# A change to a kernel

A Trainium2 kernel in raw Bass. Each change is traced through the code before it is run; then its result is given, and at the end why.

## The kernel

This version passes the check below. Parts that the changes do not touch are left out, as marked.

~~~python
import itertools
from contextlib import ExitStack
import numpy as np
import concourse.bass as bass
from concourse import mybir
F32 = mybir.dt.float32
F16 = mybir.dt.float16
BF16 = mybir.dt.bfloat16
I32 = mybir.dt.int32
ALU = mybir.AluOpType
ACT = mybir.ActivationFunctionType
AX = mybir.AxisListType
ds = bass.ds
P = 128
B, S, D = 4, 512, 256
# ... lines 16 to 20 left out
HD = DH + DR
HALF = DR // 2
ATT_SCALE = float(HD) ** -0.5
# ... lines 24 to 34 left out
class Tensors:
    def __init__(self, nc, ctx, stage):
        self.nc, self.ctx, self.stage, self.sems = nc, ctx, stage, []
    def sb(self, name, shape, dt=F32):
        return self.ctx.enter_context(self.nc.sbuf_tensor(f"{self.stage}_{name}", shape, dt))
# ... lines 40 to 43 left out
        at = self.nc.sbuf_base + (-self.nc.sbuf_base) % 32
# ... lines 45 to 48 left out
    def sem(self, name):
        self.sems.append(self.ctx.enter_context(self.nc.semaphore(f"{self.stage}_{name}")))
        return self.sems[-1]
# ... lines 52 to 54 left out
    def clear(self):
        numbers = sorted(s.num for s in self.sems)
        with self.nc.Block() as block:
            @block.gpsimd
            def _(pool):
                start = numbers[0]
                for at, n in enumerate(numbers):
# ... lines 62 to 64 left out
def wait_alone(eng, sem, value, passed):
    eng.wait_ge(sem, value)
    eng.sem_inc(passed, 1)
class Chain:
    def __init__(self, eng, sem, passed=None):
        self.eng, self.sem, self.passed, self.base, self.n = eng, sem, passed, 0, 0
    def __call__(self, ins):
        self.n += 1
        ins.then_inc(self.sem, 1)
        if self.passed is None:
            self.eng.wait_ge(self.sem, self.base + self.n)
        else:
            wait_alone(self.eng, self.sem, self.base + self.n, self.passed)
# ... lines 78 to 84 left out
class SplitWeights:
    def __init__(self, t, parts):
        self.parts = parts
        self.staged = [t.sb(f"staged{i}", list(high.shape)) for i, (_, high, _) in enumerate(parts)]
# ... lines 89 to 95 left out
    def scalar(self, act, g):
        for i in self.split_at(g):
            act.wait_ge(self.loaded[i], 16)
            act.activation(whole(self.parts[i][1]), whole(self.staged[i]), ACT.Copy).then_inc(self.high_ready, 1)
# ... lines 100 to 106 left out
def layer_norm_stage(nc, stage, X, XTh, XTl, identf, make_alongside):
    G = NT // TB
    with ExitStack() as ctx:
# ... lines 110 to 114 left out
        bank = t.banks()
# ... lines 116 to 162 left out
        def _(act):
# ... lines 164 to 166 left out
            def normalise(g):
# ... lines 168 to 170 left out
                for i in range(1, TB):
                    n = g * TB + i
                    last = act.activation(ring[:, g % 2, i, :], X[:, n, :], ACT.Identity, scale=rs[:, n:n + 1], bias=shift[:, n:n + 1])
                last.then_inc(norm_act, 1)
            def copy_turned(g):
                for k in range(KD):
                    act.wait_ge(xpose_ready, g * KD + k + 1)
                    act.activation(XTh[:, k, tok(g)], bank[g % 2 * KD + k][:, :], ACT.Copy).then_inc(high_ready, 1)
# ... lines 179 to 194 left out
                if g >= 2:
                    pe.wait_ge(low_ready, KD * (g - 1))
                for k in range(KD):
                    for i in range(TB):
                        ins = pe.transpose(bank[g % 2 * KD + k][:, i * P:(i + 1) * P], ring[:, g % 2, i, k * P:(k + 1) * P],
                                           identf[:, :])
                    ins.then_inc(xpose_ready, 1)
        @block.sync
        def _(sp):
            alongside.sync(sp)
        @block.gpsimd
        def _(pool):
            alongside.gpsimd(pool)
def constants_stage(nc, x, cos, sin, X, identf, identb, upper_neg, cosT, sinT):
    with ExitStack() as ctx:
        t = Tensors(nc, ctx, "const")
        loaded, cleared, made = t.sem("loaded"), t.sem("cleared"), t.sem("made")
        block = t.block()
        @block.sync
        def _(sp):
            sp.dma_start(X[:, :, :], x.rearrange("b (t p) d -> p (b t) d", p=P)).then_inc(loaded, 16)
            sp.dma_start(cosT[:, :], cos).then_inc(loaded, 16)
            sp.dma_start(sinT[:, :], sin).then_inc(loaded, 16)
            sp.wait_ge(loaded, 48)
        @block.gpsimd
        def _(pool):
            pool.memset(identf[:, :], 0.0).then_inc(cleared, 1)
            pool.memset(upper_neg[:, :], 0.0).then_inc(cleared, 1)
            pool.wait_ge(cleared, 2)
            pool.affine_select(out=identf[:, :], in_=identf[:, :], compare_op=ALU.not_equal, fill=1.0, base=0,
                               pattern=[[-1, P]], channel_multiplier=1).then_inc(made, 1)
            pool.affine_select(out=upper_neg[:, :], in_=upper_neg[:, :], compare_op=ALU.is_ge, fill=-1e30, base=0,
                               pattern=[[-1, P]], channel_multiplier=1).then_inc(made, 1)
            pool.wait_ge(made, 2)
            pool.tensor_copy(identb[:, :], identf[:, :]).then_inc(made, 1)
            pool.wait_ge(made, 3)
def attention_stage(nc, X, XTh, XTl, weights, identf, identb, upper_neg, cosT, sinT, ffn_w, split_w, nope, xn_rows):
    (wrh, wrl), (wxh, wxl), (wuh, wul), (woh, wol) = weights
    QN_AT, LAT_AT, KR_AT = 0, NH * DH, NH * DH + LAT
    NG, NPR = B * NH, B * NH // 2
    QK = DR + 3 * DH
    with ExitStack() as ctx:
        t = Tensors(nc, ctx, "att")
        Q, KB = t.sb("Q", [P, NH, 2, S], F16), t.sb("KB", [P, NH, S], F16)
# ... lines 239 to 244 stand in the diff
        vh, vl = v[:, :, :, :, 0, :], v[:, :, :, :, 1, :]
        both = t.sb("both", [P, TB, DH])
        prob = t.sb("prob", [P, 2, 10 * P])
        pth, ptl = t.sb("pth", [P, 2, 10 * P], F16), t.sb("ptl", [P, 2, 10 * P], F16)
        nmax = t.sb("nmax", [P, 2, TB])
        rinv = t.sb("rinv", [P, TB])
        O = t.sb("O", [P, 2, TB, D])
        oTh, oTl = t.sb("oTh", [P, KD, S], F16), t.sb("oTl", [P, KD, S], F16)
        zeros = t.sb("zeros", [1, D])
        piece, halves = t.sb("piece", [P, 2, PIECE]), t.sb("halves", [P, 2, 2, PIECE], F16)
        bank = t.banks()
        sem = t.sem
# ... lines 257 to 262 stand in the diff
        pT_ready, pT_high, pT_low = sem("pT_ready"), sem("pT_high"), sem("pT_low")
        out_ready, inverted, out_copied = sem("out_ready"), sem("inverted"), sem("out_copied")
        passed, zeros_made, rows_cleared, ones_made = sem("passed"), sem("zeros_made"), sem("rows_cleared"), sem("ones_made")
        piece_in, piece_out = [[sem(f"piece_{what}{i}") for i in range(2)] for what in ("in", "out")]
        nope_out, nope_in = {n: sem(f"{n}_out") for n in ("qn", "kn")}, [sem(f"nope_in{i}") for i in range(2)]
        piece_high, piece_low = sem("piece_high"), sem("piece_low")
        block = t.block()
        units = [(2, [(3, 0)]), (3, [(2, 0)]), (4, [(1, 0), (0, 2 * P)])]
        p_at = {3: 0, 2: 4 * P, 1: 7 * P, 0: 9 * P}
        chunks = [(0, 4 * P), (4 * P, 3 * P), (7 * P, 3 * P)]
        START = [("qn", 0), ("lat", 0), ("kn", 0), ("kr", 0), ("pair", 0), ("pair", 1), ("v", 0)]
        def job_at(g):
            b, h = divmod(g, NH)
            if h % 2 == 0:
                pr = g // 2 + 2
                return ("pair", pr) if pr < NPR else None
            name = {1: "oT", 3: "op", 5: "lat", 7: "qn", 9: "kn", 11: "kr", 13: "v"}.get(h)
            n = b - 1 if h < 5 else b + 1
            return (name, n) if name and 0 <= n < B else None
        done = START + [job_at(g) for g in range(NG) if job_at(g)] + [("oT", B - 1), ("op", B - 1)]
        nth = {job: n for n, job in enumerate(done)}
        nth_second = {job: n for n, job in enumerate(j for j in done if j[0] != "lat")}
        ropes = [j for j in done if j[0] in ("pair", "kr")]
        turn = {job: n for n, job in enumerate(ropes)}
        def wait_drained(eng, job):
            eng.wait_ge(first_drained, nth[job] + 1)
            if job in nth_second:
                eng.wait_ge(second_drained, nth_second[job] + 1)
        def moved_by(pr):
            return 16 * 4 * (pr // 2 + 1)
        HALF_IN = 16 * 7
        @block.sync
        def _(sp):
            sp.wait_ge(zeros_made, 1)
            sp.dma_start(xn_rows[0:1, :], zeros[:, :]).then_inc(rows_cleared, 16)
            def load(n):
                e, q = divmod(n, PIECES)
                sp.dma_start(piece[:, n % 2, :], ffn_w[e, q, :, :]).then_inc(piece_in[n % 2], 16)
            def store(n):
                e, q = divmod(n, PIECES)
                sp.wait_ge(piece_low, n + 1)
                sp.dma_start(split_w[e, :, :].rearrange("p (x n) -> p x n", x=2)[:, :, q * PIECE:(q + 1) * PIECE],
                             halves[:, n % 2, :, :]).then_inc(piece_out[n % 2], 16)
            def put_nope(job):
# ... lines 307 to 310 left out
                for x, part in enumerate((qnh, qnl) if what == "qn" else (knh, knl)):
                    sp.dma_start(nope[what == "kn", x, :, :].rearrange("(t p) n -> p t n", p=P), part[:, :, :]).then_inc(nope_out[what], 16)
            def get_nope(job, half):
# ... lines 314 to 318 left out
                for r, x in enumerate((0, 0, 1) if what == "qn" else (0, 1, 0)):
                    rows = slice(DR + r * DH, DR + (r + 1) * DH)
                    to = Q[rows, heads, 1, :] if what == "qn" else KB[rows, heads, :]
                    sp.dma_start(to, nope[what == "kn", x, half * P:(half + 1) * P, :].rearrange("(h d) n -> d h n", d=DH)
                                 ).then_inc(nope_in[half], 16)
            def get_keys(b, half):
                heads = slice(half * NH // 2, (half + 1) * NH // 2)
                sp.wait_ge(rope_low, turn["kr", b] + 1)
                sp.dma_start(KB[0:DR, heads, :], krl[:, :].unsqueeze(1).broadcast_to([DR, NH // 2, S])).then_inc(nope_in[half], 16)
            def assemble(pr):
# ... lines 329 to 331 left out
                sp.wait_ge(rope_high, turn["pair", pr] + 1)
                for x in range(2):
                    rows = slice(x * DR, (x + 1) * DR)
                    sp.dma_start(Q[0:DR, 2 * p + x, :, :], pair[rows, pr % 2, 0, :].unsqueeze(1).broadcast_to([DR, 2, S])
                                 ).then_inc(moved[pr % 2], 16)
                sp.wait_ge(rope_low, turn["pair", pr] + 1)
                for x in range(2):
                    rows = slice(x * DR, (x + 1) * DR)
                    sp.dma_start(Q[DR:2 * DR, 2 * p + x, 0, :], pair[rows, pr % 2, 1, :]).then_inc(moved[pr % 2], 16)
# ... lines 341 to 358 left out
                if b + 1 < B:
                    if h == 9:
                        put_nope(("qn", b + 1))
                    if h == 11:
                        put_nope(("kn", b + 1))
                        get_nope(("qn", b + 1), 0)
                    if h == 13:
                        get_keys(b + 1, 0)
                        get_nope(("kn", b + 1), 0)
                if g % 2:
                    n = g // 2
                    store(n)
                    if n + 2 < NE * PIECES:
                        load(n + 2)
            for i in range(2):
                sp.wait_ge(piece_out[i], 16 * (NE * PIECES // 2))
            sp.wait_ge(rows_cleared, 16)
        @block.tensor
        def _(pe):
            def project(out, wh, wl, at, width, b):
                tok = slice(b * S, (b + 1) * S)
                for k in range(KD):
                    ins = product3(pe, out, (wh[:, k, at:at + width], wl[:, k, at:at + width]), (XTh[:, k, tok], XTl[:, k, tok]),
                                   k == 0, k == KD - 1)
                return ins
            def values(x):
                for i in (2 * x, 2 * x + 1):
                    ins = product3(pe, bank[x][:, (i % 2) * D:(i % 2 + 1) * D],
                                   (ckh[:, i * P:(i + 1) * P], ckl[:, i * P:(i + 1) * P]), (wuh[:, D:], wul[:, D:]), True, True)
                return ins
            def turn_output(b, k):
                for i in range(TB):
                    ins = pe.transpose(bank[k][:, i * P:(i + 1) * P], O[:, b % 2, i, k * P:(k + 1) * P], identf[:, :])
                return ins
            def project_output(x):
                for i in (2 * x, 2 * x + 1):
                    for k in range(KD):
                        tok = slice(i * P, (i + 1) * P)
                        ins = product3(pe, bank[x][:, (i % 2) * D:(i % 2 + 1) * D], (oTh[:, k, tok], oTl[:, k, tok]),
                                       (woh[:, k, :], wol[:, k, :]), k == 0, k == KD - 1)
                return ins
            def keys(x):
                return product3(pe, bank[x][:, :], (wuh[:, x * P:(x + 1) * P], wul[:, x * P:(x + 1) * P]),
                                (ckh[:, :], ckl[:, :]), True, True)
            def turn_half(job):
                at = turn[job] % 2
# ... lines 405 to 410 stand in the diff
                if what in ("kn", "v"):
                    wait_drained(pe, ("lat", n))
                if what == "oT":
                    pe.wait_ge(out_copied, (n + 1) * NH)
                if what == "op":
                    wait_drained(pe, ("oT", n))
            def first_half(job):
                if job is None:
                    return
                what, n = job
# ... lines 421 to 426 stand in the diff
                    ins = project(bank[0][:, :], wxh, wxl, KR_AT, P, n)
                elif what == "lat":
                    ins = project(bank[0][0:LAT, :], wxh, wxl, LAT_AT, LAT, n)
                elif what == "qn":
                    ins = project(bank[0][:, :], wxh, wxl, QN_AT, P, n)
                elif what == "kn":
                    ins = keys(0)
                elif what == "v":
                    ins = values(0)
                elif what == "oT":
                    ins = turn_output(n, 0)
                else:
                    ins = project_output(0)
                ins.then_inc(first_ready, 1)
            def second_half(job):
                if job is None or job[0] == "lat":
                    return
                what, n = job
                wait_inputs(job)
                if nth_second[job]:
                    pe.wait_ge(second_drained, nth_second[job])
                if what in ("pair", "kr"):
                    ins = turn_half(job)
                elif what == "qn":
                    ins = project(bank[1][:, :], wxh, wxl, QN_AT + P, P, n)
                elif what == "kn":
                    ins = keys(1)
                elif what == "v":
                    ins = values(1)
                elif what == "oT":
                    ins = turn_output(n, 1)
                else:
                    ins = project_output(1)
                ins.then_inc(second_ready, 1)
            def scores(g, u):
                b, h = divmod(g, NH)
                if u == 0 and g % 2 == 0:
                    pe.wait_ge(moved[g // 2 % 2], moved_by(g // 2))
                    pe.wait_ge(rope_high, turn["kr", b] + 1)
                    pe.wait_ge(nope_in[h // (NH // 2)], HALF_IN * (b + 1))
                if g >= 1:
                    pe.wait_ge(prob_ready, 3 * (g - 1) + u + 1)
                bk, tiles = units[u]
                for i, at in tiles:
# ... lines 471 to 497 left out
                        pe.matmul(bank[7][:, out_at:out_at + 2 * (DH + 1)], pth[:, g % 2, at:at + P],
                                  v[:, b % 2, j, h, :, :].rearrange("p x d -> p (x d)"), start=j == 0, stop=False)
                        ins = pe.matmul(bank[7][:, out_at:out_at + DH + 1], ptl[:, g % 2, at:at + P], v[:, b % 2, j, h, 0, :],
                                        start=False, stop=j == i)
                ins.then_inc(out_ready, 1)
            first_half(START[0])
            for job, following in zip(START, START[1:] + [None]):
                first_half(following)
                second_half(job)
            for u in range(3):
                scores(0, u)
            for g in range(NG):
                job, more = job_at(g), g + 1 < NG
                transpose_probs(g, 0)
                transpose_probs(g, 1)
                if more:
                    scores(g + 1, 0)
                first_half(job)
                if g >= 1:
                    weigh_values(g - 1)
                if more:
                    scores(g + 1, 1)
                transpose_probs(g, 2)
                if more:
                    scores(g + 1, 2)
                second_half(job)
            weigh_values(NG - 1)
            for job in (("oT", B - 1), ("op", B - 1)):
                first_half(job)
                second_half(job)
        @block.scalar
        def _(act):
            def probs(g, u):
                bk, tiles = units[u]
                act.wait_ge(max_ready, 3 * g + u + 1)
                for i, at in tiles:
                    n = (i + 1) * P
                    ins = act.activation(prob[:, g % 2, p_at[i]:p_at[i] + n], bank[bk][:, at:at + n], ACT.Exp,
                                         bias=nmax[:, g % 2, i:i + 1])
                ins.then_inc(prob_ready, 1)
            def high_probs(g, c):
                at, n = chunks[c]
                act.wait_ge(pT_ready, 3 * g + c + 1)
                act.activation(pth[:, g % 2, at:at + n], bank[5 + (3 * g + c) % 2][:, 0:n], ACT.Copy).then_inc(pT_high, 1)
# ... lines 542 to 549 stand in the diff
                if x == 0:
                    act.wait_ge(first_ready, nth[job] + 1)
                else:
                    act.wait_ge(second_ready, nth_second[job] + 1)
                if what in ("qn", "kn") and n:
                    act.wait_ge(nope_out[what], 32 * n)
                if what == "lat":
                    act.activation(ckh[:, :], bank[0][0:LAT, :], ACT.Copy).then_inc(lat_high, 1)
                elif what == "qn":
                    act.activation(qnh[:, x, :], bank[x][:, :], ACT.Copy).then_inc(qn_high, 1)
                elif what == "kn":
                    act.activation(knh[:, x, :], bank[x][:, :], ACT.Copy, scale=ATT_SCALE).then_inc(kn_high, 1)
                elif what == "v":
                    act.activation(vh[:, n % 2, 2 * x:2 * x + 2, :, 0:DH],
# ... lines 564 to 569 stand in the diff
                act.wait_ge(second_ready, nth_second[job] + 1)
                if what == "kr":
                    ins = act.activation(KA[:, n % 2, :], bank[1][:, :], ACT.Copy)
                else:
                    if n >= 2:
                        act.wait_ge(moved[n % 2], moved_by(n - 2))
                    ins = act.activation(pair[:, n % 2, 0, :], bank[1][:, :], ACT.Copy)
                ins.then_inc(rope_high, 1)
                if r >= 2:
                    act.wait_ge(rope_low, r - 1)
                act.activation(rope[:, r % 2, :], bank[1][:, :], ACT.Copy).then_inc(second_drained, 1)
            for job in START:
                high_half(job, 0)
                high_half(job, 1)
            probs(0, 0)
            probs(0, 1)
            for g in range(NG):
                job, last, more = job_at(g), job_at(g - 1) if g else None, g + 1 < NG
                high_probs(g, 0)
                probs(g, 2)
                if last:
                    high_half(last, 1)
                high_probs(g, 1)
                if more:
                    probs(g + 1, 0)
                if job:
                    high_half(job, 0)
                high_probs(g, 2)
                if more:
                    probs(g + 1, 1)
            for x in range(2):
                high_half(("oT", B - 1), x)
        @block.vector
        def _(dve):
            halves_of = lambda a: a[:, :].rearrange("p (b x r) -> p b x r", x=2, r=HALF)
            for x in range(2):
                dve.tensor_scalar(halves_of(swap)[:, :, x, :], halves_of(identf)[:, :, 1 - x, :], -1.0, None, ALU.mult).then_inc(swap_made, 1)
            dve.memset(zeros[:, :], 0.0).then_inc(zeros_made, 1)
            dve.memset(vh[:, :, :, :, DH:DH + 1], 1.0).then_inc(ones_made, 1)
            dve.memset(vl[:, :, :, :, DH:DH + 1], 0.0).then_inc(ones_made, 1)
            def maxima(g, u):
                bk, tiles = units[u]
                dve.wait_ge(score_ready, 3 * g + u + 1)
                for i, at in tiles:
                    ins = dve.tensor_reduce(nmax[:, g % 2, i:i + 1], bank[bk][:, at:at + (i + 1) * P], AX.X, ALU.max,
                                            negate=True)
                ins.then_inc(max_ready, 1)
            def low_probs(g, c):
                at, n = chunks[c]
                dve.wait_ge(pT_high, 3 * g + c + 1)
                dve.tensor_tensor(ptl[:, g % 2, at:at + n], bank[5 + (3 * g + c) % 2][:, 0:n], pth[:, g % 2, at:at + n],
                                  ALU.subtract).then_inc(pT_low, 1)
            def outputs(g):
                at = g % 2 * 2 * P
                return bank[7][:, at:at + TB * 2 * (DH + 1)].rearrange("p (i x d) -> p i x d", x=2, d=DH + 1)
            def invert_sums(g):
                dve.wait_ge(out_ready, g + 1)
                dve.reciprocal(rinv[:, :].unsqueeze(2), outputs(g)[:, :, 0, DH:DH + 1]).then_inc(inverted, 1)
                dve.tensor_copy(both[:, :, :], outputs(g)[:, :, 1, 0:DH]).then_inc(inverted, 1)
                dve.wait_ge(inverted, 3 * g + 2)
                dve.tensor_tensor(both[:, :, :], outputs(g)[:, :, 0, 0:DH], both[:, :, :], ALU.add).then_inc(inverted, 1)
            def normalise(g):
                b, h = divmod(g, NH)
                dve.wait_ge(inverted, 3 * g + 3)
                dve.tensor_tensor(O[:, b % 2, :, h * DH:(h + 1) * DH], both[:, :, :],
                                  rinv[:, :].unsqueeze(2).broadcast_to([P, TB, DH]), ALU.mult).then_inc(out_copied, 1)
            def drain(job, x):
                what, n = job
                if what in ("lat", "pair", "kr") and x:
                    return
                if what in ("pair", "kr", "op"):
                    if x == 0:
                        dve.wait_ge(first_ready, nth[job] + 1)
                    else:
                        dve.wait_ge(second_ready, nth_second[job] + 1)
                if what in ("pair", "kr"):
# ... lines 646 to 657 stand in the diff
                elif what == "lat":
                    dve.wait_ge(lat_high, n + 1)
                    ins = dve.tensor_tensor(ckl[:, :], bank[0][0:LAT, :], ckh[:, :], ALU.subtract)
                elif what == "qn":
                    dve.wait_ge(qn_high, 2 * n + x + 1)
                    ins = dve.tensor_tensor(qnl[:, x, :], bank[x][:, :], qnh[:, x, :], ALU.subtract)
                elif what == "kn":
                    dve.wait_ge(kn_high, 2 * n + x + 1)
                    ins = dve.scalar_tensor_tensor(knl[:, x, :], bank[x][:, :], ATT_SCALE, knh[:, x, :], ALU.mult,
                                                   ALU.subtract)
                elif what == "v":
                    dve.wait_ge(v_high, 2 * n + x + 1)
                    tiles = slice(2 * x, 2 * x + 2)
                    ins = dve.tensor_tensor(vl[:, n % 2, tiles, :, 0:DH], bank[x][:, :].rearrange("p (i h d) -> p i h d", i=2, d=DH),
                                            vh[:, n % 2, tiles, :, 0:DH], ALU.subtract)
                else:
                    dve.wait_ge(oT_high, 2 * n + x + 1)
                    ins = dve.tensor_tensor(oTl[:, x, :], bank[x][:, :], oTh[:, x, :], ALU.subtract)
                ins.then_inc(second_drained if x else first_drained, 1)
            for job in START:
                drain(job, 0)
                drain(job, 1)
            for u in range(3):
                maxima(0, u)
            for g in range(NG):
                job, last, more = job_at(g), job_at(g - 1) if g else None, g + 1 < NG
                low_probs(g, 0)
                if more:
                    maxima(g + 1, 0)
                if last:
                    drain(last, 1)
                low_probs(g, 1)
                if g >= 1:
                    invert_sums(g - 1)
                if more:
                    maxima(g + 1, 1)
                if g >= 1:
                    normalise(g - 1)
                if job:
                    drain(job, 0)
                low_probs(g, 2)
                if more:
                    maxima(g + 1, 2)
            invert_sums(NG - 1)
            normalise(NG - 1)
            for job in (("oT", B - 1), ("op", B - 1)):
                for x in range(2):
# ... lines 705 to 710 stand in the diff
                    return
                r = turn[job]
                wait_alone(pool, rope_high, r + 1, passed)
                wait_alone(pool, second_drained, nth_second[job] + 1, passed)
                if what == "kr":
                    if n:
                        for half in range(2):
                            wait_alone(pool, nope_in[half], HALF_IN * n, passed)
                    ins = pool.tensor_tensor(krl[:, :], rope[0:DR, r % 2, :], KA[0:DR, n % 2, :], ALU.subtract)
                else:
                    ins = pool.tensor_tensor(pair[:, n % 2, 1, :], rope[:, r % 2, :], pair[:, n % 2, 0, :], ALU.subtract)
                ins.then_inc(rope_low, 1)
            def high_piece(n):
                wait_alone(pool, piece_in[n % 2], 16 * (n // 2 + 1), passed)
                if n >= 2:
                    wait_alone(pool, piece_out[n % 2], 16 * (n // 2), passed)
                pool.tensor_copy(halves[:, n % 2, 0, :], piece[:, n % 2, :]).then_inc(piece_high, 1)
            def low_piece(n):
                wait_alone(pool, piece_high, n + 1, passed)
# ... lines 730 to 740 stand in the diff
def ffn_stage(nc, stage, ins, X, split_w, xn_rows, y_rows, row_moves, c, out, split_in):
    G, C = NT // TB, UNITS
    PAIR = TOPK * NT
    identf = c["identf"]
    with ExitStack() as ctx:
        t = Tensors(nc, ctx, stage)
        sb, sem = t.sb, t.sem
        w_at = t.slab("w_at", NE * 2 * WCOLS * 2)
        W = t.at("W", [P, NE * 2 * WCOLS], F16, w_at)
        back = t.at("back", [P, TOPK * G, TB, D], F32, w_at)
        b12, b3b = sb("b12", [P, 2, NE * KH]), sb("b3b", [P, NE, D])
        wg, bg = sb("wg", [P, KD, NE]), sb("bg", [P, NE])
        wgh, wgl = sb("wgh", [P, KD, NE], F16), sb("wgl", [P, KD, NE], F16)
        first = t.slab("first", NT * D * 4)
        XN = t.at("XN", [P, NT, D], F32, first)
        h = [t.at(f"h{n}", [P, KH, ST], F32, first + n * KH * ST * 4) for n in range(2)]
        split_at = first + 2 * KH * ST * 4
        hh = [t.at(f"hh{n}", [P, KH, ST], F16, split_at + n * KH * ST * 4) for n in range(2)]
        hl = [t.at(f"hl{n}", [P, KH, ST], F16, split_at + n * KH * ST * 4 + KH * ST * 2) for n in range(2)]
        second = t.slab("second", 2 * KD * S * 4)
        XTh, XTl = (t.at(n, [P, 2, KD, S], F16, second + i * 2 * KD * S * 2) for i, n in enumerate(("XTh", "XTl")))
        in_row = t.at("in_row", [P, PAIR, P], F16, second)
        xs = t.at("xs", [P, 2, 2, D], F32, second)
        xTh, xTl = sb("xTh", [P, KD, ST], F16), sb("xTl", [P, KD, ST], F16)
        y = sb("y", [P, 2, 2, D])
        stats, mv = sb("stats", [P, NT, 6]), sb("mv", [P, NT, 2])
        sd, rs, shift = sb("sd", [P, NT]), sb("rs", [P, NT]), sb("shift", [P, NT])
        grid, two = [P, NT, NE], [P, TOPK, NT, NE]
        expert_m8, keep, apart = sb("expert_m8", grid), sb("keep", [P, NE, NT]), sb("apart", [P, 2, NE])
        tile_start, before, ones = sb("tile_start", [P, NTILE]), sb("before", [P, P], BF16), sb("ones", [P, P], BF16)
        rows16, cols16 = sb("rows16", [P, P], F16), sb("cols16", [P, C], F16)
        token_f = sb("token_f", [P, NT])
        logit, prob, same, rest = (sb(n, grid) for n in ("logit", "prob", "same", "rest"))
        mask, both = sb("mask", two), sb("both", grid, BF16)
        col = sb("col", [P, NT])
        counts, running, begin = sb("counts", [P, NE, NT]), sb("running", [P, NE, NT]), sb("begin", [P, 2, NE])
        filled_i, sizes_i = sb("filled_i", [P, NE], I32), sb("sizes_i", [P, 2, NE], I32)
        sizes, ends, jump = sb("sizes", [P, 2, NE]), sb("ends", [P, 2, NE]), sb("jump", [P, NE])
        where, picked = sb("where", grid), sb("picked", two)
        slot_f, slot_i = sb("slot_f", [P, PAIR]), sb("slot_i", [P, PAIR], I32)
        col_f, row_f = sb("col_f", [P, PAIR]), sb("row_f", [P, PAIR])
        at_col = sb("at_col", [P, PAIR, C], F16)
        second_f, place_f, spare_f = sb("second_f", [P, C]), sb("place_f", [P, C]), sb("spare_f", [P, C])
        from_rows, to_rows = sb("from_rows", [P, C], I32), sb("to_rows", [P, C], I32)
# ... lines 785 to 787 left out
        bank = t.banks()
# ... lines 789 to 811 left out
        def units_of(j, par):
            return sum(units(i) for i in range(par, j + 1, 2))
# ... lines 814 to 824 left out
        def _(sp):
# ... lines 826 to 836 left out
            for j in range(NTILE):
# ... lines 838 to 840 left out
                if j == 0:
                    halves = lambda a: a.rearrange("p (x n) -> p x n", x=2)
                    to, src = halves(tile_weights(0)), halves(src)
                    sp.dma_start(to[:, :, 0:W2_AT], src[:, :, 0:W2_AT]).then_inc(first_in, 16)
                    sp.wait_ge(xs_loaded[0], 32)
                    sp.dma_start(to[:, :, W2_AT:], src[:, :, W2_AT:]).then_inc(weights[0], 16)
# ... lines 847 to 908 left out
        def _(pe):
            def turn(g):
# ... lines 911 to 928 left out
            turn(0)
            for g in range(G):
                if g + 1 < G:
                    turn(g + 1)
# ... lines 933 to 1004 left out
        def _(act):
            def normalise(g):
                act.wait_ge(scale_ready, g + 1)
                for n in range(g * TB + 1, g * TB + TB):
                    ins_ = act.activation(XN[:, n, :], X[:, n, :], ACT.Identity, scale=rs[:, n:n + 1], bias=shift[:, n:n + 1])
                ins_.then_inc(norm_act, 1)
            def copy_turned(g):
                if g >= 2:
                    act.wait_ge(logits_ready, g - 1)
                for k in range(KD):
                    act.wait_ge(xpose_ready, g * KD + k + 1)
                    act.activation(XTh[:, g % 2, k, :], bank[g % 2 * KD + k][:, :], ACT.Copy).then_inc(xt_high, 1)
# ... lines 1017 to 1022 left out
            for g in range(G):
# ... lines 1024 to 1026 left out
                if g == 0:
                    act.wait_ge(loaded, 32)
                    act.activation(wgh[:, :, :], wg[:, :, :], ACT.Copy).then_inc(wg_high, 1)
# ... lines 1030 to 1043 left out
            def high_in(j):
                act.wait_ge(xT_ready, j + 1)
                n = width(j)
                act.activation(xTh[:, :, 0:n], bank[0][:, 0:KD * n].rearrange("p (k n) -> p k n", k=KD), ACT.Copy).then_inc(xT_high, 1)
# ... lines 1048 to 1061 left out
            for g in range(G):
                act.wait_ge(back_loaded[G + g], 16)
                for n in range(TB):
                    ins_ = act.activation(back[:, G + g, n, :], back[:, G + g, n, :], ACT.Copy,
                                          scale=gate[:, 1, g * TB + n:g * TB + n + 1])
# ... lines 1067 to 1246 left out
class SplitProjection:
# ... lines 1248 to 1290 left out
    def scalar(self, act, j):
        if j in self.HIGH_AT:
            i = self.HIGH_AT.index(j)
            act.wait_ge(self.scaled, i + 1)
            act.activation(self.hi[:, :], self.w[:, :], ACT.Copy).then_inc(self.high, 1)
class SsmWeights:
    def __init__(self, t, ins, split, wih, wil, conv_w, conv_b, dt_bias, neg_a, d_col):
        self.ins, self.split, self.wih, self.wil, self.conv_w, self.conv_b = ins, split, wih, wil, conv_w, conv_b
# ... lines 1299 to 1301 left out
        ins, loaded = self.ins, self.loaded
# ... lines 1303 to 1321 left out
def ssm_project_stage(nc, XTh, XTl, weights, outs, identf, b_rows):
# ... lines 1323 to 1328 left out
    with ExitStack() as ctx:
        t = Tensors(nc, ctx, "proj")
        sb, sem = t.sb, t.sem
# ... lines 1332 to 1343 left out
        bank = t.banks()
        names = ("cleared a_exp a_ready dt_psum dt_read dt_exp dt_u dt_done da_done ft_done suffix_done steps hi_done lo_done "
                 "conv_psum copied tapped silu z_psum z_done xt_psum xt_done b_psum b_done g_psum g_done "
                 "turn_psum turned pieces b_stored ordered pool_ordered passed").split()
# ... lines 1348 to 1354 left out
        def _(pe):
# ... lines 1356 to 1396 left out
            def turn_x(b, late):
                pe.wait_ge(s["silu"], (b + 1) * CB)
                if b == 2:
                    pe.wait_ge(s["turned"], 2 * PAIRS)
                if b == 3:
                    pe.wait_ge(s["turned"], 4 * PAIRS)
# ... lines 1403 to 1411 left out
            def turn_by_heads(rows, before, chunks_read):
                pe.wait_ge(s["xt_done"], 2 + chunks_read)
                pe.wait_ge(s["turned"], before)
# ... lines 1415 to 1420 left out
            def turn_carried():
                pe.wait_ge(s["turned"], PAIRS)
# ... lines 1423 to 1426 left out
            def spread_ends(par):
                pe.wait_ge(s["turned"], 3 * PAIRS)
# ... lines 1429 to 1437 left out
            for b in range(B):
                for c in range(XB):
# ... lines 1440 to 1442 left out
                    elif c:
# ... lines 1444 to 1469 left out
        def _(act):
# ... lines 1471 to 1476 left out
            act.activation(e, e, ACT.Exp, scale=-1.0).then_inc(s["dt_exp"], 1)
            act.activation(neg_a[:, :], neg_a[:, :], ACT.Exp).then_inc(s["a_exp"], 1)
            act.activation(u, u, ACT.Relu).then_inc(s["dt_u"], 1)
            def first_tap(N):
# ... lines 1481 to 1484 left out
                act.activation(taps[:, n % 3, :], bank[n % 3][:, :], ACT.Copy, scale=conv_w[:, ORDER[n], SK - 1:SK]).then_inc(s["copied"], 1)
            def silu(N):
# ... lines 1487 to 1493 left out
                elif n == 1:
# ... lines 1495 to 1506 left out
            def keep_x(b, i):
                act.wait_ge(s["xt_psum"], b * TB + i + 1)
                act.activation(dtx[:, b * TB + i, :], bank[5 + i % 2][:, :], ACT.Copy).then_inc(s["xt_done"], 1)
            def keep_by_heads(out, first):
                for r in range(PAIRS):
                    act.wait_ge(s["turn_psum"], first + r + 1)
                    act.activation(out[:, 2 * r:2 * r + 2, :, :].rearrange("p b i (a h) -> p b (i a) h", a=2),
                                   bank[5 + r][:, :].rearrange("p (c b h) -> p b c h", b=2, c=2 * TB), ACT.Copy).then_inc(s["turned"], 1)
            def decay_rows(par):
                chunks = TB - par
                for r in range(PAIRS):
                    act.wait_ge(s["turn_psum"], (3 + par) * PAIRS + r + 1)
                    act.activation(dec[:, 2 * r:2 * r + 2, par::2, :],
                                   bank[5 * (1 - par) + r][:, 0:chunks * P].rearrange("p (i b h) -> p b i h", i=chunks, b=2),
                                   ACT.Copy).then_inc(s["turned"], 1)
            first_tap(0)
            first_tap(1)
            for N in range(NB):
# ... lines 1525 to 1538 left out
                if n == 1:
# ... lines 1540 to 1542 left out
                    act.activation(Bt[:, :, :].rearrange("p i n -> p (i n)"), bank[7][:, :], ACT.Copy).then_inc(s["b_done"], 1)
                if n == 2:
                    act.wait_ge(s["g_psum"], b + 1)
                    act.activation(G[:, b, :], bank[7][:, :], ACT.Copy).then_inc(s["g_done"], 1)
                if (b, n) == (2, 0):
                    act.wait_ge(s["dt_done"], 1)
                    act.wait_ge(s["a_ready"], 1)
                    act.activation(dA, dT, ACT.Exp, scale=neg_a[:, :]).then_inc(s["da_done"], 1)
                if (b, n) == (2, 2):
                    keep_by_heads(dtt, 0)
                if (b, n) == (2, 4):
                    for r in range(PAIRS):
                        act.wait_ge(s["turn_psum"], PAIRS + r + 1)
                        for x in range(2):
                            ins = act.activation(
                                Ftok[:, r * S:(r + 1) * S].rearrange("p (j k x h) -> p x j k h", k=16, x=2, h=2)[:, x, :, :, :],
                                bank[5 + r][:, :].rearrange("p (j x k h) -> p x j k h", k=16, x=2, h=2)[:, x, :, :, :], ACT.Copy)
                        ins.then_inc(s["turned"], 1)
# ... lines 1561 to 1615 left out
        def _(pool):
            link = Chain(pool, s["pool_ordered"], s["passed"])
            def scale_x(b):
                wait_alone(pool, s["xt_psum"], (b + 1) * TB, s["passed"])
# ... lines 1620 to 1624 left out
            wait_alone(pool, s["da_done"], 1, s["passed"])
            wait_alone(pool, s["turn_psum"], PAIRS, s["passed"])
# ... lines 1627 to 1636 left out
            wait_alone(pool, s["turned"], PAIRS, s["passed"])
            def weigh(n):
                wait_alone(pool, s["xt_done"], n + 3, s["passed"])
# ... lines 1640 to 1664 left out
def ssm_heads_stage(nc, ins, X, inputs, weights, identf, b_rows, d_col):
# ... lines 1666 to 1672 left out
    with ExitStack() as ctx:
        t = Tensors(nc, ctx, "ssm")
        sb, sem = t.sb, t.sem
# ... lines 1676 to 1686 left out
        bank = t.banks(3)
# ... lines 1688 to 1695 left out
        ones_done, sum_cleared, passed = sem("ones_done"), sem("sum_cleared"), sem("passed")
# ... lines 1697 to 1712 left out
        inters = {at: (0, q) for q, at in enumerate((8, 10, 13, 15))}
        for b in range(1, B):
            updates |= {PAIRS_B * (b - 1) + 16 + 2 * c: (b, c) for c in range(NC - 1)}
            inters |= {PAIRS_B * b + at: (b, q) for q, at in enumerate((-2, 2, 6, 9))}
        finishes = {PAIRS_B * b + at: (b, q) for b in range(B)
                    for q, at in enumerate((13 if b == 0 else 11, 19, 27, 35 if b + 1 < B else 34))}
# ... lines 1719 to 1847 left out
        def _(act):
            def window(p):
# ... lines 1850 to 1855 left out
                for x in range(2):
                    ins = act.activation(windows[half(x), p % WINDOWS, :, (2 * x + h) * SP_:(2 * x + h + 1) * SP_],
                                         chunks[half(x), :, at:at + SP_], ACT.Copy)
                ins.then_inc(window_done, 1)
            def keep_decay(b, q):
# ... lines 1861 to 1864 left out
                act.activation(carried[:, :], bank[2][:, CH:], ACT.Copy).then_inc(decay_kept, 1)
# ... lines 1866 to 1869 left out
            def root(b):
# ... lines 1871 to 1874 left out
                act.activation(sd[:, :], ssum[:, :], ACT.Sqrt, scale=1.0 / SD, bias=eps[:, :]).then_inc(sd_done, 1)
# ... lines 1876 to 1879 left out
            act.activation(pick(SH // 4, SH // 2), hot(SH // 4, SH // 2), ACT.Copy, scale=UNSCALE).then_inc(more_picks, 1)
            act.activation(FTh[:, :, :], FT[:, :, :], ACT.Copy, scale=1.0 / UNSCALE).then_inc(ft_high, 1)
            for p in range(LAST):
                if WINDOWS <= p < NP:
                    window(p)
                if p == 2:
                    for bb in range(2):
                        for x in range(2):
                            at = bb * SH + x * SH // 2
                            ins = act.activation(
                                select[:, bb * XB:(bb + 1) * XB, :].rearrange("p q (g x h r) -> p x (q g) h r", x=2, h=2, r=SP_)[:, x, :, :, :],
                                identf[:, at:at + SH // 2].rearrange("p (k h) -> p k h", h=2).unsqueeze(3).broadcast_to([P, 16, 2, SP_]),
                                ACT.Copy, scale=UNSCALE)
# ... lines 1893 to 1895 left out
                if p in (24, 26, 28, 30, 40, 42, 44, 46):
                    q = p % 8 // 2
                    x = skip[:, (2 + (p >= 40)) * XB + q, :]
                    act.activation(x, x, ACT.Copy, scale=d_col[:, q:q + 1]).then_inc(x_scaled, 1)
# ... lines 1900 to 2003 left out
        def _(pool):
            def mult(p):
                b = p // PAIRS_B
                wait_alone(pool, scan_done, p + 1, passed)
                pool.tensor_tensor(slots[p % RING], slots[p % RING], G[:, b, :], ALU.mult).then_inc(mult_done, 1)
            def weigh(b, i):
                n = b * TB + i
                if n >= 2:
                    wait_alone(pool, upd_psum, min((n - 2) // TB * (NC - 1) + 2 * ((n - 2) % TB) + 2, ((n - 2) // TB + 1) * (NC - 1)), passed)
                pool.tensor_tensor(per_head(edtx[:, n % 2, :, :].rearrange("p a d -> p (a d)")), per_head(dtx[:, n, :]), wide(Etok[:, b, i, :]),
                                   ALU.mult).then_inc(edtx_done, 1)
            def fade(b, c):
                wait_alone(pool, state_done, b * (NC - 1) + c, passed)
# ... lines 2017 to 2050 left out
def attention_layer(nc, ins, X, c, ffn_w, split_w, nope, xn_rows):
    with ExitStack() as ctx:
        t = Tensors(nc, ctx, "attw")
        identb, upper_neg = t.sb("identb", [P, P], BF16), t.sb("upper_neg", [P, P], BF16)
        cosT, sinT = t.sb("cosT", [P, S]), t.sb("sinT", [P, S])
        constants_stage(nc, ins["x"], ins["cos"], ins["sin"], X, c["identf"], identb, upper_neg, cosT, sinT)
        pair = lambda name, shape: (t.sb(name + "h", shape, F16), t.sb(name + "l", shape, F16))
        XTh, XTl = pair("XT", [P, KD, B * S])
        wr, wx = pair("wr", [P, KD, NH * DR]), pair("wx", [P, KD, NH * DH + LAT + 2 * DR])
        wu, wo = pair("wu", [LAT, NH * 2 * DH]), pair("wo", [P, KD, D])
# ... lines 2061 to 2065 left out
        attention_stage(nc, X, XTh, XTl, (wr, wx, wu, wo), c["identf"], identb, upper_neg, cosT, sinT, ffn_w,
# ... lines 2067 to 2128 left out
~~~

## The check

Each version is built for the chip and then run in the instruction-level simulator with its race detector on. The run must end, and the outputs must be finite and agree with the reference within bounds. A version can fail by a data race, a semaphore race, a deadlock, NaN or inf, wrong values, a read of memory that it has not written, or a refusal by the build. The simulator fills memory that was never written with NaN and refuses most reads of bytes that still belong to an earlier tile.

## Change 1, to the kernel above

~~~diff
--- before.py
+++ after.py
@@ -239,6 +239,7 @@
         KA, krl = t.sb("KA", [P, 2, S], F16), t.sb("krl", [DR, S], F16)
         turned, rope = t.sb("turned", [P, 2, 2, S]), t.sb("rope", [P, 2, S])
         pair, swap = t.sb("pair", [P, 2, 2, S], F16), t.sb("swap", [P, P])
+        raw = t.sb("raw", [P, 2, S])
         qnh, qnl, knh, knl = (t.sb(n, [P, 2, S], F16) for n in ("qnh", "qnl", "knh", "knl"))
         ckh, ckl = t.sb("ckh", [LAT, S], F16), t.sb("ckl", [LAT, S], F16)
         v = t.sb("v", [P, 2, TB, NH, 2, DH + 1], F16)
@@ -257,6 +258,7 @@
         first_ready, second_ready = sem("first_ready"), sem("second_ready")
         first_drained, second_drained = sem("first_drained"), sem("second_drained")
         swap_made, rope_high, rope_low = sem("swap_made"), sem("rope_high"), sem("rope_low")
+        raw_ready, cos_done = sem("raw_ready"), sem("cos_done")
         moved = [sem(f"moved{i}") for i in range(2)]
         lat_high, qn_high, kn_high, v_high, oT_high = (sem(n) for n in ("lat_high", "qn_high", "kn_high", "v_high", "oT_high"))
         score_ready, max_ready, prob_ready = sem("score_ready"), sem("max_ready"), sem("prob_ready")
@@ -405,6 +407,7 @@
                 pe.wait_ge(swap_made, 2)
                 pe.wait_ge(first_drained, nth[job] + 1)
                 pe.matmul(bank[1][:, :], swap[:, :], turned[:, at, 1, :], start=True, stop=False)
+                pe.wait_ge(cos_done, turn[job] + 1)
                 return pe.matmul(bank[1][:, :], identf[:, :], turned[:, at, 0, :], start=False, stop=True)
             def wait_inputs(job):
                 what, n = job
@@ -421,6 +424,7 @@
                 wait_inputs(job)
                 if nth[job]:
                     pe.wait_ge(first_drained, nth[job])
+                    pe.wait_ge(raw_ready, sum(nth[j] < nth[job] for j in ropes))
                 if what == "pair":
                     ins = project(bank[0][:, :], wrh, wrl, n % (NH // 2) * P, P, n // (NH // 2))
                 elif what == "kr":
@@ -542,8 +546,7 @@
             def high_half(job, x):
                 what, n = job
                 if what in ("pair", "kr"):
-                    if x:
-                        high_rope(job)
+                    high_rope(job) if x else copy_raw(job)
                     return
                 if what not in ("lat", "qn", "kn", "v", "oT") or (what == "lat" and x):
                     return
@@ -564,6 +567,13 @@
                                    bank[x][:, :].rearrange("p (i h d) -> p i h d", i=2, d=DH), ACT.Copy).then_inc(v_high, 1)
                 else:
                     act.activation(oTh[:, x, :], bank[x][:, :], ACT.Copy).then_inc(oT_high, 1)
+            def copy_raw(job):
+                what, n = job
+                r = turn[job]
+                act.wait_ge(first_ready, nth[job] + 1)
+                if r >= 2:
+                    act.wait_ge(cos_done, r - 1)
+                act.activation(raw[:, r % 2, :], bank[0][:, :], ACT.Copy, scale=ATT_SCALE if what == "kr" else 1.0).then_inc(raw_ready, 1)
             def high_rope(job):
                 what, n = job
                 r = turn[job]
@@ -646,12 +656,11 @@
                     r = turn[job]
                     if r >= 2:
                         dve.wait_ge(second_ready, nth_second[ropes[r - 2]] + 1)
-                    for at, table in enumerate((cosT, sinT)):
-                        to = turned[:, r % 2, at, :]
-                        if what == "kr":
-                            ins = dve.scalar_tensor_tensor(to, bank[0][:, :], ATT_SCALE, table[:, :], ALU.mult, ALU.mult)
-                        else:
-                            ins = dve.tensor_tensor(to, bank[0][:, :], table[:, :], ALU.mult)
+                    to = turned[:, r % 2, 1, :]
+                    if what == "kr":
+                        ins = dve.scalar_tensor_tensor(to, bank[0][:, :], ATT_SCALE, sinT[:, :], ALU.mult, ALU.mult)
+                    else:
+                        ins = dve.tensor_tensor(to, bank[0][:, :], sinT[:, :], ALU.mult)
                 elif what == "op":
                     xt = X[:, n * TB + 2 * x:n * TB + 2 * x + 2, :].rearrange("p i d -> p (i d)")
                     ins = dve.tensor_tensor(xt, bank[x][:, :], xt, ALU.add)
@@ -705,6 +714,15 @@
                     drain(job, x)
         @block.gpsimd
         def _(pool):
+            def cosine(job):
+                what, n = job
+                if what not in ("pair", "kr"):
+                    return
+                r = turn[job]
+                wait_alone(pool, raw_ready, r + 1, passed)
+                if r >= 2:
+                    wait_alone(pool, second_ready, nth_second[ropes[r - 2]] + 1, passed)
+                pool.tensor_tensor(turned[:, r % 2, 0, :], raw[:, r % 2, :], cosT[:, :], ALU.mult).then_inc(cos_done, 1)
             def low_rope(job):
                 what, n = job
                 if what not in ("pair", "kr"):
@@ -730,11 +748,14 @@
                 pool.tensor_tensor(halves[:, n % 2, 1, :], piece[:, n % 2, :], halves[:, n % 2, 0, :],
                                    ALU.subtract).then_inc(piece_low, 1)
             for job in START:
+                cosine(job)
                 low_rope(job)
             for g in range(NG):
                 last = job_at(g - 1) if g else None
                 if last:
                     low_rope(last)
+                if job_at(g):
+                    cosine(job_at(g))
                 if g % 2 == 0:
                     high_piece(g // 2)
                     low_piece(g // 2)
~~~

### Trace

1. Hunks in diff order.
- `raw` [P, 2, S] fp32 is added, 2·512·4 = 4096 bytes per partition.
- Semaphores `raw_ready` and `cos_done` are added.
- `turn_half` gains `pe.wait_ge(cos_done, turn[job] + 1)` between its two bank 1 matmuls.
- `first_half` gains a wait on `raw_ready` for the number of earlier rope jobs.
- `high_half` calls `copy_raw(job)` for x = 0 of `pair` and `kr`.
- `copy_raw` is new on ScalarE: bank 0 to `raw[:, r % 2, :]`, incrementing `raw_ready`.
- The VectorE drain now writes only `turned[:, r % 2, 1, :]`, the sine product.
- `cosine` is new on GpSimd: `raw` times `cosT` into `turned[:, r % 2, 0, :]`, incrementing `cos_done`.
- GpSimd calls `cosine` in the START loop and in the g loop.

2. Space and names. The growth is 4 KiB. Part of the tensor list and `PIECE` are not printed, so no total can be formed. Both new semaphores go through `t.sem`, so `clear` covers them. The total semaphore count is not visible.

3. Operands of `cosine`: `raw`, `cosT` and `turned` are all SBUF fp32, shape [128, 512], so GpSimd touches no PSUM. The ScalarE copy reads PSUM and writes fp32 SBUF, which is legal. Arithmetic: for `kr` the scale moves into the copy, so `turned[..., 0, :]` still gets bank 0 × ATT_SCALE × cos. For `pair` the scale is 1.0. The values are unchanged.

4. Is `raw` written before it is read? `cosine` waits `wait_alone(pool, raw_ready, r + 1, passed)`. The rope order is kr0 (r = 0), pair0 (1), pair1 (2), and ScalarE calls `copy_raw` in `done` order, so value r + 1 means copy r is complete. On reuse at r = 2, `act.wait_ge(cos_done, r - 1)` waits for 1, the read of kr0 from slot 0. At r = 3 it waits for 2. Both directions close.

5. Is `turned[.., 0, :]` safe? GpSimd at r = 2 waits `second_ready` for `ropes[0]`, the end of the matmul group that read slot 0. The reading matmul waits `cos_done` ≥ turn + 1. The sine half keeps its old waits, `first_drained` and `second_ready`. The extra wait sits inside an accumulation group in bank 1, but no other TensorE instruction comes between its two matmuls, so the partial sum keeps its bits.

6. Can bank 0 be overwritten while `copy_raw` still reads it? `first_half` for pair0 (nth = 4) waits `raw_ready` ≥ 1 (kr). For pair1 (nth 5) it waits ≥ 2, and for v (nth 6) ≥ 3. A later job counts every earlier rope. That removes the TensorE-write against ScalarE-read hazard.

7. Is there a cycle at the start? TensorE issues first(kr), second(kn), first(pair0), second(kr), first(pair1), second(pair0). first(pair0) needs copy_raw(kr); ScalarE reaches it after high_half(kn, 1), whose second_ready comes from second(kn), already issued. second(kr) needs cosine(kr), which is GpSimd's first real work. copy_raw(pair0) comes after high_rope(kr), which needs second(kr), issued before first(pair1) asks for `raw_ready` ≥ 2. cosine(pair1) follows low_rope(pair0), which needs second(pair0), issued before second(pair1). The start has no cycle.

8. A middle trip, g = 4: job pair4, last None (h = 3 has name "op" with n = -1). TensorE first_half(pair4) comes early in the trip; ScalarE copy_raw follows probs(5, 0), whose scores TensorE issued before that first_half. GpSimd runs cosine before `high_piece(2)`, having finished `low_piece(1)` of g = 2. Piece 1's load was an early one, and later loads such as `load(2)` come at g = 1 in the sync loop. TensorE second_half at the end of the trip then gets `cos_done`. Some sync lines are left out; the printed ones show no back edge. At g = 62, `job_at` gives pr = 33, which is None with NPR = 32, if NH is 16; the tail jobs oT and op use neither new path, only the `raw_ready` total, which ScalarE has already supplied.

9. Semaphore discipline: `raw_ready` is incremented by ScalarE alone and `cos_done` by GpSimd alone, each in queue order. Every wait is a count from one producer, and GpSimd's waits use `wait_alone`. No ambiguous wait appears.

10. Who else touches bank 0 while `copy_raw` reads it? VectorE's drain for the same job does:
`dve.wait_ge(first_ready, nth[job] + 1)`, then `dve.tensor_tensor(to, bank[0][:, :], sinT[:, :], ALU.mult)`.
ScalarE does:
`act.wait_ge(first_ready, nth[job] + 1)`, then `act.activation(raw[:, r % 2, :], bank[0][:, :], ...)`.
Both wait on the same increment, for kr0 value 4, and nothing after that. Both read all 128 partitions and 512 columns of bank 0.

11. Might another edge order them? ScalarE's extra wait, `cos_done` ≥ r - 1, concerns job r - 2. VectorE's extra wait, `second_ready` of `ropes[r - 2]`, is also two ropes back. VectorE does not wait on `raw_ready`, and ScalarE does not wait on `first_drained`. Neither is ordered before the other, on kr0 or on any later rope job.

12. Does a pair of reads matter? The Trainium skill's PSUM page says any two different engines among TensorE, ScalarE and VectorE on one bank and quadrant at once raise `PSUM_COLLISION`, with ScalarE read against VectorE read included, and the readers mostly get wrong data. By contrast, the printed two-reader paths have an edge: `qn` has VectorE wait `qn_high`, `low_probs` waits `pT_high`, and `probs` waits `max_ready`. Before the change, VectorE was the only reader of bank 0 for rope jobs, so this exposure is new.

13. Timing at kr0: both engines may be released by TensorE's same increment with equal-width reads, so overlap is likely. In the START loop VectorE's previous work is drain(kn, 1), which follows ScalarE's kn copy, so VectorE may arrive somewhat later. No semaphore makes the intervals disjoint.

14. Weighing. The slot reuse, bank overwrite, counts and start order all close. The unordered bank 0 reads by ScalarE and VectorE remain, first met at kr0 and repeated for every pair. The one doubt is whether the race detector counts a read against a read as a PSUM bank conflict; the chip does. The forecast is a data race through that bank conflict.

Verdict before the run: it fails with a data race (chance of passing: 30 in 100).

### Result

The version failed with a data race.

~~~text
PsumBankConflict: PSUM bank conflict (core 0): DVE READ(att_bank0) and the earlier Activation READ(att_bank0) both use PSUM bank 0, partitions 0-31, and nothing orders them: the earlier instruction is Activation instruction #34 and engine DVE is only synchronized with Activation instructions through #33.
Prior Instruction I-5167 : ACT Activation wait:S[att_first_ready]>=4 out=[dt.float32@att_raw_set:[[1024, 128], [1, 512]]] in=[dt.float32@att_bank0_set:[[512, 128], [1, 512]], 0, 0.11180339887498948, 0] func=ActivationFunctionType.Copy  update:S[att_raw_ready]++1
Current Instruction I-6368 : DVE TensorScalarPtr wait:S[att_first_ready]>=4 out=[dt.float32@att_turned_set+512:[[2048, 128], [1, 512]]] in=[dt.float32@att_bank0_set:[[512, 128], [1, 512]], 0.11180339887498948, dt.float32@attw_sinT_set:[[512, 128], [1, 512]]] op0=AluOpType.mult reverse0=False op1=AluOpType.mult reverse1=False apply_transpose=False is_tensor_scalar_addr=False is_scalar_tensor_tensor=True is_tensor_tensor_scan=False negate_second_output=False  update:S[att_first_drained]++1
~~~

## Trying a fix

Step 10 found this: both instructions in `PsumBankConflict` wait only `first_ready` >= 4, kr0's count. DVE is synchronized through Activation #33, while `copy_raw` is #34. The sine read needs `raw_ready` >= r + 1, matching the other high-before-low bank readers; one wait covers every rope job.

~~~diff
--- before.py
+++ after.py
@@ -657,4 +657,5 @@
                     if r >= 2:
                         dve.wait_ge(second_ready, nth_second[ropes[r - 2]] + 1)
+                    dve.wait_ge(raw_ready, r + 1)
                     to = turned[:, r % 2, 1, :]
                     if what == "kr":
~~~

ScalarE increments `raw_ready` once per rope job, so r + 1 covers the copy's read before VectorE's. The new edge could deadlock, but `copy_raw` needs only `probs(g + 1, 0)`, whose `maxima(g + 1, 0)` VectorE issues earlier, and `cos_done` from two ropes back. START also closes. No space or semaphore is added. The remaining doubt is a second fault in the GpSimd or left-out sync order that this conflict hid. Chance of passing: 88 in 100.

The patched version passed the check.

The run confirms that the wait on `raw_ready` orders the two reads and that the check passes; the patched version was not run on a chip. The patch cures the fault and keeps the cosine work on GpSimd. It gives up the overlap of the two bank 0 reads. The forecast's "needs only `probs(g + 1, 0)`" is false: `copy_raw` also waits on `first_ready` and follows `high_probs(g, 1)` in ScalarE's queue. `high_probs` waits on `pT_ready`, and the lines of `transpose_probs` are left out, so for the middle trips the absence of a deadlock rests on the run that passed.

## Why change 1 failed

The message says that both reads use one bank and quadrant and that nothing orders them; the Trainium skill's PSUM page says that two engines that access one bank and quadrant at the same time collide, reads against reads included. Before the change VectorE alone read bank 0 for rope jobs, so no order between readers was needed. On a chip an overlap raises `PSUM_COLLISION` and mostly returns wrong data; whether these two overlap there was not run.

The trace in hindsight. The forecast was right, and for the right cause. Steps 10 to 12 decided it.

Step 10 is false in one quotation: for kr0 it shows "`dve.tensor_tensor(to, bank[0][:, :], sinT[:, :], ALU.mult)`". That is the `pair` branch; kr0 takes `scalar_tensor_tensor`, printed as TensorScalarPtr.

Step 13's "overlap is likely" was a guess about timing. Step 8 rested partly on left-out sync lines.

The result settles step 14's doubt: the checker does count a read against a read as a PSUM bank conflict. The patched version passed with one more wait, so no second fault was hidden from the check.

To carry over. When work on one bank and quadrant of PSUM is split between ScalarE and VectorE, check that a semaphore orders their accesses, two reads included; a shared wait on the producer releases both and orders neither.
